# A change to a kernel

A Trainium2 kernel in Tile. Each change is traced through the code before it is run; then its result is given, and at the end why.

## The inputs

From the reference program:

~~~python
kernel_name = 'mk_cond_seq_d4_seqx_r4_e9a80c'
~~~

The reference program's inputs, by name, type and shape:

~~~text
x: float32 [4, 512, 288]
cond_1152: float32 [4, 288]
L0_cond_w_adaln: float32 [288, 1728]
L0_cond_b_adaln: float32 [1728]
L0_cond_w_qkv: float32 [288, 864]
L0_cond_b_qkv: float32 [864]
L0_cond_w_proj: float32 [288, 288]
L0_cond_b_proj: float32 [288]
L0_cond_w_gate: float32 [288, 4]
L0_cond_w1: float32 [4, 288, 1152]
L0_cond_b1: float32 [4, 1152]
L0_cond_w2: float32 [4, 1152, 288]
L0_cond_b2: float32 [4, 288]
L1_cond_W_qkv: float32 [288, 864]
L1_cond_b_qkv: float32 [864]
L1_cond_W_proj: float32 [288, 288]
L1_cond_b_proj: float32 [288]
L1_cond_W_fc1: float32 [288, 1152]
L1_cond_b_fc1: float32 [1152]
L1_cond_W_fc2: float32 [1152, 288]
L1_cond_b_fc2: float32 [288]
L1_cond_W_ada: float32 [288, 1728]
L1_cond_b_ada: float32 [1728]
L2_cond_P: float32 [288, 64]
L2_cond_W: float32 [2016, 288]
L2_cond_b: float32 [2016]
L3_cond_ln1_w: float32 [288]
L3_cond_ln1_b: float32 [288]
L3_cond_wq: float32 [288, 288]
L3_cond_wk: float32 [288, 288]
L3_cond_wv: float32 [288, 288]
L3_cond_wo: float32 [288, 288]
L3_cond_wo_b: float32 [288]
L3_cond_ln2_w: float32 [288]
L3_cond_ln2_b: float32 [288]
L3_cond_fc1_w: float32 [288, 1152]
L3_cond_fc1_b: float32 [1152]
L3_cond_fc2_w: float32 [1152, 288]
L3_cond_fc2_b: float32 [288]
L3_cond_ada_w: float32 [288, 1728]
L3_cond_ada_b: float32 [1728]
~~~

## The kernel

This version passes the check below. Parts that the changes do not touch are left out, as marked.

~~~python
from contextlib import ExitStack
import concourse.bass as bass
import concourse.tile as tile
from concourse import mybir
from concourse.masks import make_identity
from concourse._compat import with_exitstack
F32 = mybir.dt.float32
I32 = mybir.dt.int32
AF = mybir.ActivationFunctionType
ALU = mybir.AluOpType
AX = mybir.AxisListType
PSUM = bass.MemoryType.PSUM
B, T, C = 4, 512, 288
P = 128
NT = T // P
KC, CP = 3, 96
MC, RR = 2, 32
CR = (MC + 1) * P
H, D, DP = 16, 18, 32
NG, GH = 4, 4
HC = P // D
OR = 64
FF = 1152
NF = FF // P
FW = 3
E = 4
HB = B // 2
HT = HB * NT
SW = 256
NS = 2 * HB * T // SW + E - 1
# ... lines 31 to 36 stand in the diff
NTAYLOR = 8
WR = 256
TINY = 1e-37
@with_exitstack
def kernel_body(ctx: ExitStack, tc: tile.TileContext, a: dict, out: bass.AP):
    nc = tc.nc
    cst = ctx.enter_context(tc.tile_pool(name="cst", bufs=1))
    wt = ctx.enter_context(tc.tile_pool(name="wt", bufs=1))
    stream = ctx.enter_context(tc.tile_pool(name="stream", bufs=3))
    bgp = ctx.enter_context(tc.tile_pool(name="bgp", bufs=2))
    small = ctx.enter_context(tc.tile_pool(name="small", bufs=4))
    act = ctx.enter_context(tc.tile_pool(name="act", bufs=2))
    psum = ctx.enter_context(tc.tile_pool(name="psum", bufs=1, space=PSUM))
    banks = {"sc": 4, "de": 3}
    def bank(tag, name):
        return psum.tile([P, 512], F32, tag=tag, name=name, bufs=banks[tag])
    def misc(name):
        return bank("de", name)
    last = [None]
    def mm(*args, **kwargs):
        ins = nc.tensor.matmul(*args, **kwargs).ins
        if last[0] is not None:
            ordered(ins, last[0])
        last[0] = ins
# ... lines 61 to 68 left out
    queues = {nc.sync: "SP", nc.scalar: "ACT"}
    def take(engine, instruction):
        taken[engine] = instruction.ins
    def beside_of(engine, instruction):
        if engine in taken:
            ordered(instruction.ins, taken[engine])
    def in_turn(engine, instruction):
        beside_of(engine, instruction)
        take(engine, instruction)
    ident = cst.tile([P, P], F32, tag="ident", name="ident")
    make_identity(nc, ident)
# ... lines 80 to 83 left out
    earlier = cst.tile([P, E, E], F32, tag="earlier", name="earlier")
# ... lines 85 to 100 left out
    def counted(name, n, step, base=0, along=0):
        whole = act.tile([P, (MC + 1) * FW * P], I32, tag="rt", name=f"{name}i", bufs=1)
        nc.gpsimd.iota(
            whole[:, 0:n], pattern=[[step, n]], base=base, channel_multiplier=along
        )
        t = cst.tile([P, n], F32, tag=name, name=name)
        nc.gpsimd.tensor_copy(t, whole[:, 0:n])
        return t
    lanes = counted("lanes", P, 1)
    tiles = counted("tiles", 2 * NS1 + 1, P)
    slots = counted("slots", NS1, 1)
    fulls = counted("fulls", 2 * HB * T // SW, SW)
    rows3 = counted("rows3", FW, 1, along=FW)
    tokens = counted("tokens", 2 * HT, P, along=1)
    av = psum.tile([P, 512], F32, tag="av", name="av")
    nc.vector.memset(av, 0.0)
    maxima = []
    for n in range(2):
        m = cst.tile([P, NT, NG * DP], F32, tag=f"max{n}", name=f"max{n}")
        nc.gpsimd.memset(m, 0.0)
        maxima.append(m)
    cT = cst.tile([CP, KC, B], F32, tag="cT", name="cT")
    nc.sync.dma_start(cT, a["cT"])
    siluT = cst.tile([CP, KC, RR], F32, tag="siluT", name="siluT")
    nc.gpsimd.memset(siluT, 0.0)
    adab0 = small.tile([CP, 6, KC], F32, tag="short6", name="adab0s", bufs=1)
# ... lines 127 to 136 left out
    def full_chunks(dst, src, queue=nc.sync):
        f = 0
        while f < MC * P:
            n = min(P - f % P, CP - f % CP)
            beside_of(
                queues.get(queue),
                last_transfer(queue,
                    dst[f % P : f % P + n, f // P], src[f % CP : f % CP + n, f // CP]
# ... lines 145 to 147 left out
    def remainder(dst, src, rows, queue=nc.sync):
        for r in rows:
            beside_of(
# ... lines 151 to 156 left out
    def short_rows(dst, src, name, queue, got=None):
# ... lines 158 to 160 left out
        if not early:
            got = small.tile([CP, n, KC], F32, tag=f"short{n}", name=f"{name}s", bufs=1)
# ... lines 163 to 169 left out
    def rows_of(t, c, r, cols):
        rows = slice(0, P) if c < MC else slice(r * RR, (r + 1) * RR)
        return t[rows, c, cols]
    def runs(g):
        got = []
# ... lines 175 to 215 left out
    def matrix(t):
        return t[:, 0 : (MC + 1) * FW * P].rearrange("p (m n) -> p m n", m=MC + 1)
# ... lines 218 to 220 left out
        t = wt.tile([P, W1R], F32, tag="w1", name=f"w1_{l}_{n}", bufs=4)
        features(matrix(t), a[f"w1_{l}"][0, n])
        return t
    def second_weights(l):
        b1 = wt.tile([P, NF], F32, tag="b1", name=f"b1_{l}", bufs=2)
        w2 = []
        def part(n):
            f = slice(n * FW, (n + 1) * FW)
            w2.append(wt.tile([P, W2R], F32, tag="w2", name=f"w2_{l}_{n}", bufs=FW))
            to = w2[n][:, 0 : FW * C].rearrange("p (f c) -> p f c", c=C)
# ... lines 231 to 233 left out
        return b1, w2, [lambda n=n: part(n) for n in range(NF // FW)]
# ... lines 235 to 239 left out
    dram = ctx.enter_context(tc.tile_pool(name="dram", bufs=1, space=bass.MemoryType.DRAM))
    by_rows = [(0, 1)]
    gates, shifts, scales = {}, {}, {}
    def modulation(l):
        queue = nc.gpsimd
        bias = wt.tile([P, MC + 1, 6], F32, tag="adab", name=f"adab{l}", bufs=2)
        mod = wt.tile([P, 4, MC + 1, B], F32, tag="mod", name=f"mod{l}", bufs=2)
        gate = wt.tile([B, 2, C], F32, tag="gate", name=f"gate{l}", bufs=2)
        for i in range(2):
            gates[l, i] = dram.tile([B, C], F32, tag=f"gate{l}_{i}", name=f"gates{l}_{i}")
            if (l, i) in by_rows:
                for kept, n in ((shifts, "shift"), (scales, "scale")):
                    kept[l, i] = dram.tile([B, C], F32, tag=f"{n}{l}_{i}", name=f"{n}s{l}_{i}")
        def half(i):
            pieces, whole = [], l > 0 or i > 0
# ... lines 255 to 295 left out
            if (l, i) in by_rows:
                for q, kept in ((1, shifts[l, i]), (2, scales[l, i])):
                    r = slice(q * RR, q * RR + B)
                    for k in range(KC):
                        row = a[f"adab{l}"][:, 3 * i + q - 1, k : k + 1].rearrange("p k -> k p")
                        to = rows[r, k * CP : (k + 1) * CP]
# ... lines 302 to 327 left out
            sh, sc = mod[:, 2 * i, :, :], mod[:, 2 * i + 1, :, :]
# ... lines 329 to 345 left out
    def transposed(src, dst, name, evacuate, n=P):
        for kc in range(KC):
            yield T // 2
            ps = misc(f"{name}_{kc}")
            for t in range(NT):
                mm(
# ... lines 352 to 354 left out
                    is_transpose=True,
# ... lines 356 to 359 left out
    def moments(name, b, eps):
# ... lines 361 to 364 left out
        def step(t):
            beside_of("DVE", nc.vector.bn_stats(st[:, t, :], x[:, b * NT + t, :]))
            nc.vector.bn_aggr(mv[:, t, :], st[:, t, :])
            if t == NT - 1:
                nc.vector.tensor_scalar_add(ve, mv[:, :, 1], eps)
                ins = nc.gpsimd.tensor_tensor(rstd, ve, mhalf, ALU.pow)
# ... lines 371 to 373 left out
    def standardized(l, i, b, eps):
# ... lines 375 to 377 left out
        def scaled(t):
            def one(o, i):
# ... lines 380 to 393 left out
    def laid(xn, hT, l, i, b, mod):
        def evacuate(o, ps, kc):
            take(
                "ACT",
                nc.scalar.activation(
# ... lines 399 to 401 left out
                    bias=mod[:, 2 * i, kc, b : b + 1],
# ... lines 403 to 407 left out
        return pool.tile([P, MC + 1, T], F32, tag="hT", name=name)
# ... lines 409 to 412 left out
        row = gates[l, i][b : b + 1, :]
# ... lines 414 to 447 left out
        w, _ = dots(k, m[0:n, k:C], v[0:n, 0 : C - k], n)
# ... lines 449 to 453 left out
    def reflections():
# ... lines 455 to 464 left out
        ps = bank("de", "psback")
        nc.tensor.matmul(ps[0:RK, 0:C], lhsT=back, rhs=pT[:, 0:C], start=True, stop=True)
        nc.vector.tensor_copy(pT[:, 0:C], ps[0:RK, 0:C])
        for k in range(RK):
            n = RK - k
            def one(name):
# ... lines 471 to 474 left out
            rest, ins = dots(k, tail, tail, n)
# ... lines 476 to 492 left out
    def subspace():
        nc.gpsimd.memset(uT[0:RK], 0.0)
        nc.gpsimd.tensor_copy(uT[0:RK, 0:RK], ident[0:RK, 0:RK])
        kept = dram.tile([RK, C + 2], F32, tag="kept", name="kept")
# ... lines 497 to 514 left out
    def exponential():
        flat = dram.tile([B, RK * RK], F32, tag="flat", name="flat")
        parts, side = RK * RK // WR, 3
        bias = bgp.tile([side * RR, WR], F32, tag="rbias", name="rbias", bufs=1)
        nc.gpsimd.memset(bias, 0.0)
        for first in range(0, parts, side):
            ns = range(first, min(first + side, parts))
            pieces = []
            for q, n in enumerate(ns):
# ... lines 524 to 526 left out
                to = bias[q * RR : q * RR + B]
# ... lines 528 to 567 left out
        ps = turned_round("psup", up)
# ... lines 569 to 586 left out
        ps = turned_round("psm", m)
# ... lines 588 to 619 left out
    inside = [False]
    def tick(both=False):
# ... lines 622 to 624 left out
    def attention(l, w, mod, eps, feed, ticks, hT=None, then=None, also=()):
        name = f"a{l}"
        groups = [(b, g) for b in range(B) for g in range(NG)]
        inside[0] = True
        with ExitStack() as es:
            pool = es.enter_context(tc.tile_pool(name=name, bufs=2))
            hTs, xns, vs, qks, raws, outs, gbs = {}, {}, {}, {}, {}, {}, {}
# ... lines 632 to 738 left out
            def shift(r):
                ps = misc(f"{name}sh{r}")
                m = maxima[r % 2]
                for t in range(NT):
                    mm(
# ... lines 744 to 746 left out
                        is_transpose=True,
# ... lines 748 to 762 left out
            def collect(r):
                b, g = groups[r]
                raw = raws.pop(r)
                if g == 0:
                    for n in ("o", "r"):
                        outs[b, n] = pool.tile(
# ... lines 769 to 781 left out
            def invert(r):
# ... lines 783 to 785 left out
                one = pool.tile([GH, T], F32, tag="one", name=f"{name}one{r}", bufs=1)
# ... lines 787 to 834 left out
            def others(r):
                jobs, steps = {}, [[] for _ in range(2 * NT)]
# ... lines 837 to 867 left out
                if g == 0 and b > 1:
                    jobs["X"] = project(b - 2, 1)
                if r >= feed.loads_from and (r + 1) % feed.loads_every == 0:
                    for k in feed.loads_at:
                        if loads:
                            steps[k].append(loads.pop(0))
                for when, k, step in also:
                    if when == r:
                        steps[k].append(step)
                if r == n - 1:
                    while loads:
                        steps[6].append(loads.pop(0))
                    spaced(feed.begin())
                return jobs, feed.beside(r, jobs, pieces, spaced), steps
            def work_off(jobs, pieces):
                for one in pieces:
                    if one in jobs:
                        next(jobs[one], None)
            def places_of_first():
                for f in range(NF):
                    q = f * feed.width % T
                    if q == 0:
                        n = f * feed.width // T
                        tag = f"qk{n % 2}" if n < 4 else "p"
                        t = pool.tile([P, T], F32, tag=tag, name=f"{name}f{f}", bufs=tags[tag])
                    yield t[:, q : q + feed.width]
# ... lines 894 to 896 left out
            if hT is None:
                xns[0] = at_once(standardized(l, 0, 0, eps))
                first.insert(0, activations(0))
            else:
                hTs[0] = hT
# ... lines 902 to 904 left out
            def started(jobs):
                for kind, job in jobs.items():
                    if kind != "R":
                        next(job)
            jobs, _, steps = others(0)
            jobs["X"], jobs["Y"] = values(0, 0), values(0, 2)
            started(jobs)
            for t, pieces in enumerate(("QQQQ", "QQQQQ", "XXXXX", "YYYYY")):
# ... lines 913 to 915 left out
                work_off(jobs, pieces)
# ... lines 917 to 919 left out
            for r in range(1, n):
                jobs, pieces, steps = others(r)
                started(jobs)
                if r == NG and then is not None:
                    beside.insert(0, then)
                for k in range(gaps):
# ... lines 926 to 934 left out
                    work_off(jobs, pieces.get(k, ""))
                    if k == gaps - 1:
                        for kind, job in jobs.items():
# ... lines 938 to 940 left out
                    some = ticks if r < feed.sorts_from else ticks // 2
                    if k % 2 and (k + 3) % (gaps // some) == 0:
                        tick()
            jobs, _, steps = others(n)
            jobs["A"] = feed.activations()
            started(jobs)
            for k in range(NT + 1):
# ... lines 948 to 951 left out
                work_off(jobs, feed.last_pieces[k])
# ... lines 953 to 959 left out
            inside[0] = False
            hidden = feed.first(places_of_first())
            next(hidden)
            sums(n - 1, 2)
            sums(n - 1, 3)
            drain(hidden)
# ... lines 966 to 969 left out
            rest = feed.third()
            for _ in range(feed.ahead):
                next(rest)
            for t in range(NT // 2):
                drain(project(B - 1, t))
            drain(rest)
    def drain(work):
        for _ in work:
            pass
    def add_gated(y, g, tt, name):
        t = act.tile([P, C], F32, tag="gated", name=name, bufs=3)
        nc.vector.tensor_mul(t, y, g)
# ... lines 982 to 988 stand in the diff
        ahead = 3 * NF
        def __init__(self, name, items):
            self.name, self.items = name, items
            self.hms, self.its, self.streamed = {}, {}, 0
            self.alone = True
        def loads(self, l):
            w1, second = [], []
            self.weights = w1, second
            def first(n):
                w1.append(matrix(first_weights(l, n)))
            def rest(n):
                if n == 0:
                    b1, w2, parts = second_weights(l)
                    second.extend([b1, w2])
                    self.parts = parts
                self.parts[n]()
            parts = range(NF // FW)
            return [lambda n=n: first(n) for n in parts] + [lambda n=n: rest(n) for n in parts]
        def beside(self, r, jobs, pieces, spaced):
            return pieces
        def went(self, columns):
            self.streamed += 0 if self.alone else columns
# ... lines 1011 to 1025 stand in the diff
            for r, (i, f) in enumerate(chunks):
# ... lines 1027 to 1033 stand in the diff
                        stop=(c == MC - 1),
                    )
                    self.went(self.width)
                    yield
# ... lines 1038 to 1048 stand in the diff
                ps = bank("de", f"{self.name}o{i}_{t}")
                for f in range(NF):
                    mm(
                        ps[:, 0:C],
                        lhsT=hm[f][:, t * P : (t + 1) * P],
                        rhs=w2(f),
                        start=(f == 0),
                        stop=(f == NF - 1),
                    )
                    self.went(C)
                    if f == NF - 1:
                        self.contract(i, t, ps[:, 0:C])
                    yield
        def first(self, places):
            self.its[0] = self.ready(0)
            self.places = places
            self.hms[0] = [next(places) for _ in range(4)]
            yield from self.hidden([(0, f) for f in range(4)])
        def second(self):
            self.hms[0] += list(self.places)
            yield from self.hidden([(0, f) for f in range(4, 8)])
            yield from self.hidden([(0, 8)])
        def third(self):
            yield from self.contraction(0)
        def breathe(self):
            pass
        def others(self, pool):
            chunks = [(i, f) for i in range(1, self.items) for f in range(NF)]
            tiles = self.width // P
            jobs = []
            self.alone = False
            def run(n):
                while jobs and n > 0:
                    next(jobs[0][1])
                    self.breathe()
                    jobs[0][2] -= 1
# ... lines 1085 to 1104 stand in the diff
    class Dense(Feed):
        pace = 1000
        def __init__(self, l, mod, eps, func, store):
            super().__init__(f"f{l}", B)
            self.l, self.mod = l, mod
            self.eps, self.func, self.store = eps, func, store
            self.b2 = wt.tile([P, C], F32, tag="b2", name=f"{self.name}b2", bufs=2)
            nc.sync.dma_start(self.b2, a[f"b2_{l}"].partition_broadcast(P))
            self.hTs, self.gbs = {}, {}
# ... lines 1114 to 1116 left out
        def activations(self, b=0):
            self.hTs[b] = turned(f"{self.name}hT{b}")
            yield from laid(self.xn, self.hTs[b], self.l, 1, b, self.mod)
        def ready(self, b):
            self.gbs[b] = gate_of(self.l, 1, b)
            w1, (b1, w2) = self.weights
            def bias(f):
                return b1[:, f : f + 1]
            return self.hTs.pop(b), w1, bias, lambda f: row_of(w2, f), self.func
        def event(self, b, f):
            if b + 1 < B and f == 2:
                for step in self.begin(b + 1):
                    step()
            if b + 1 < B and f == 5:
                yield from self.activations(b + 1)
# ... lines 1132 to 1134 left out
            take("DVE", nc.vector.tensor_add(y, ps, self.b2))
            nc.vector.tensor_mul(y, y, self.gbs[b])
            nc.gpsimd.tensor_add(x[:, tt, :], x[:, tt, :], y)
            if self.store:
                nc.sync.dma_start(out[b, t * P : (t + 1) * P, :], x[:, tt, :])
        def finish(self):
            with ExitStack() as es:
# ... lines 1142 to 1148 stand in the diff
        ahead = 14
# ... lines 1150 to 1164 stand in the diff
                return [wt.tile([P] + shape, dtype, tag=f"{tag}{h}", name=f"{tag}{h}") for h in (0, 1)]
            self.rank, self.cw = pair("rank", [HT, E]), pair("cw", [HT, E])
            self.place, self.two = pair("place", [2, HT], I32), pair("two", [2, HT])
            self.wrow, self.token = pair("wrow", [NS1, FW], I32), pair("token", [2 * NS1], I32)
            self.erow = pair("erow", [NS1], I32)
            self.left = wt.tile([P, 5, E], F32, tag="left", name="left")
            self.starts = wt.tile([P, 2 * E + 1], F32, tag="starts", name="starts")
            self.listed = wt.tile([P, 2 * NS], F32, tag="listed", name="listed")
            self.routing = self.sorting()
        def loads(self, l):
            w1c = self.w1c.rearrange("(e p n) c -> e p n c", e=E, n=FW)
            got = [lambda: features(self.wg[:, :, 0:E], a["wgate"])]
            def copied(dst, src):
                got.append(lambda: nc.sync.dma_start(dst, src))
            for e in range(E):
                w1 = a[f"w1_{l}"][e].rearrange("n q k c -> q n k c")
                f = 0
                while f < MC * P:
                    n = min(P - f % P, CP - f % CP)
# ... lines 1184 to 1194 stand in the diff
        def modulated(self, b):
# ... lines 1196 to 1202 stand in the diff
                    t = (self.pool or act).tile(
                        [P, C],
                        F32,
                        tag="mrow" if self.pool else "gated",
                        name=f"{name}{n}",
                        bufs=2 if self.pool else 3,
                    )
                    row = kept[self.l, 1][b : b + 1, :]
                    beside_of("SP", nc.sync.dma_start(t, row.partition_broadcast(P)))
                    rows[n] = t
            def scaled(t):
                o, i = xm[:, t, 0:C], x[:, b * NT + t, :]
                beside_of(
                    "DVE",
                    nc.vector.scalar_tensor_tensor(
                        o, i, mv[:, t, 0:1], rows["sc"], ALU.subtract, ALU.mult
                    ),
                )
# ... lines 1221 to 1232 stand in the diff
        def ranked(self, b):
            name = f"{self.name}r{b}"
            xm, h = self.xb, b // HB
            turn = self.scratch(f"{name}T")
            whole = turn[:, 0 : MC * T].rearrange("p (m t) -> p m t", m=MC)
            rest = turn[:, MC * T : MC * T + P]
            for c in range(MC):
                ps = misc(f"{name}t{c}")
                for t in range(NT):
                    mm(
                        ps[:, t * P : (t + 1) * P],
                        lhsT=xm[:, t, c * P : (c + 1) * P],
                        rhs=ident,
                        is_transpose=True,
# ... lines 1247 to 1249 left out
                take("ACT", nc.scalar.copy(whole[:, c, :], ps))
                yield
            ps = misc(f"{name}t{MC}")
            for t in range(NT):
                mm(
                    ps[t * RR : (t + 1) * RR, 0:P],
                    lhsT=xm[:, t, MC * P : C],
                    rhs=ident,
# ... lines 1258 to 1260 left out
            take("ACT", nc.scalar.copy(rest, ps[:, 0:P]))
            yield
            ps = misc(f"{name}l")
            for c in range(MC + 1):
                for t in range(NT):
                    mm(
                        ps[t * RR : (t + 1) * RR, 0:P],
                        lhsT=rows_of(self.wg, c, t, slice(0, RR)),
                        rhs=whole[:, c, t * P : (t + 1) * P]
                        if c < MC
                        else rest[t * RR : (t + 1) * RR, :],
# ... lines 1272 to 1278 left out
            mm(ps[:, 0:P], lhsT=lT, rhs=ident, is_transpose=True, start=True, stop=True)
            lg = small.tile([P, NT, E], F32, tag="lg", name=f"{name}lg", bufs=2)
            nc.vector.tensor_copy(lg, ps[:, 0:P].rearrange("p (t e) -> p t e", e=RR)[:, :, 0:E])
            q = slice(b % HB * NT, (b % HB + 1) * NT)
            yield from choose(name, lg, self.rank[h][:, q, :], self.cw[h][:, q, :])
        def placed(self, h):
# ... lines 1285 to 1297 left out
            mm(ps[:, 0 : n + E], lhsT=ones, rhs=flat, start=True, stop=False)
            sels = sel.rearrange("p t e -> p (t e)")
            mm(ps[:, 0:n], lhsT=upper, rhs=sels, start=False, stop=True)
# ... lines 1301 to 1306 left out
            def slots_of(o, v, n):
                over = t3("over", [E, 2 * HB * T // SW])[:, :, 0:n]
                shape = [P, E, n]
                nc.vector.tensor_tensor(
                    over,
                    v.unsqueeze(2).to_broadcast(shape),
                    fulls[:, 0:n].unsqueeze(1).to_broadcast(shape),
# ... lines 1314 to 1316 left out
            def before(o, v):
                prior = t3("prior", [E, E])
                nc.vector.tensor_mul(prior, earlier, v.unsqueeze(1).to_broadcast(wide4))
# ... lines 1320 to 1323 left out
            if h == 0:
                taken, a_ = t3("taken", [E]), t3("a", [E])
                nc.vector.tensor_scalar_add(left, count, 1.0 - SW)
                slots_of(used, left, HB * T // SW)
# ... lines 1328 to 1330 left out
                nc.vector.scalar_tensor_tensor(left, taken, -float(SW), count, ALU.mult, ALU.add)
                slots_of(g, left, HB * T // SW)
                before(starts[:, 0:E], g)
                nc.vector.tensor_scalar(
                    a_, at, float(NF0), float(SW), ALU.min, ALU.mult
                )
                nc.vector.tensor_scalar_mul(b, taken, float(SW))
                nc.vector.tensor_scalar(
                    d, starts[:, 0:E], float(NF0), float(SW), ALU.add, ALU.mult
# ... lines 1340 to 1343 left out
            else:
# ... lines 1345 to 1349 left out
                nc.vector.tensor_add(
                    starts[:, E : 2 * E], at, self.starts[:, 2 * E :].to_broadcast([P, E])
# ... lines 1352 to 1354 left out
            def each(v):
                return v.unsqueeze(1).to_broadcast([P, HT, E])
# ... lines 1357 to 1372 left out
            nc.vector.tensor_tensor(
                past,
                slots[:, 0:ns].unsqueeze(2).to_broadcast([P, ns, nf]),
                firsts[:, 1 : nf + 1].unsqueeze(1).to_broadcast([P, ns, nf]),
# ... lines 1377 to 1384 left out
            nc.vector.scalar_tensor_tensor(
                self.wrow[h][:, 0:ns, :],
                e.unsqueeze(2).to_broadcast([P, ns, FW]),
                float(P * FW),
                rows3.unsqueeze(1).to_broadcast([P, ns, FW]),
# ... lines 1390 to 1392 left out
            if h == 0:
                nc.vector.scalar_tensor_tensor(
                    la, starts[:, 0:E], float(SW), left, ALU.mult, ALU.add
                )
                nc.vector.scalar_tensor_tensor(lb, g, float(SW), left, ALU.mult, ALU.subtract)
# ... lines 1398 to 1400 left out
                nc.vector.tensor_sub(lk, total.to_broadcast([P, E]), lk)
                nc.vector.tensor_scalar_mul(lk, lk, float(SW))
            yield
            wide = act.tile([P, NT, CR], F32, tag="xn", name=f"{name}w", bufs=1)
# ... lines 1405 to 1408 left out
            inside = wide[:, n * (m + 1) : n * (2 * m + 1)].rearrange("p (n m) -> p n m", n=n)
            flat = two.rearrange("p j t -> p (j t)")
            nc.vector.tensor_tensor(
                past,
                flat.unsqueeze(2).to_broadcast([P, n, m + 1]),
                tiles[:, 0 : m + 1].unsqueeze(1).to_broadcast([P, n, m + 1]),
# ... lines 1415 to 1419 left out
            nc.vector.tensor_sub(inside, past[:, :, 0:m], past[:, :, 1 : m + 1])
            for j in range(2):
                o = inside[:, j * HT : (j + 1) * HT, :]
                own = tokens[:, h * HT : (h + 1) * HT]
                nc.vector.tensor_mul(o, o, own.unsqueeze(2).to_broadcast([P, HT, m]))
            def lanes_of(k):
                hot = self.scratch(f"{name}h{k}")[:, 0 : HT * P]
                hot = hot.rearrange("p (t m) -> p t m", t=HT)
                nc.vector.tensor_tensor(
                    hot,
                    lane[:, k * HT : (k + 1) * HT].unsqueeze(2).to_broadcast([P, HT, P]),
                    lanes.unsqueeze(1).to_broadcast([P, HT, P]),
# ... lines 1432 to 1435 left out
            if h == 0:
                for n in range(FW):
                    self.first_part(0, n)
                self.first_part(1, 0)
                for n in range(FW):
# ... lines 1441 to 1443 left out
            for k in range(2):
                for t in range(HT):
                    mm(
                        ps[:, 0:m],
                        lhsT=hot[:, t, :],
                        rhs=inside[:, k * HT + t, :],
# ... lines 1450 to 1456 left out
            if h == 0:
                take("DVE", nc.vector.tensor_copy(self.listed, ps[:, 0:m]))
                nc.vector.tensor_copy(self.token[0][:, 0 : 2 * NF0], self.listed[:, 0 : 2 * NF0])
            else:
                rest = self.listed[:, 2 * NF0 :]
                take("DVE", nc.vector.tensor_add(self.token[1][:, 0:k], ps[:, 0:k], rest))
                nc.vector.tensor_copy(self.token[1][:, k:], ps[:, k:m])
# ... lines 1464 to 1470 stand in the diff
            for b in range(HB):
                yield from self.ranked(b)
            yield from self.placed(0)
        def beside(self, r, jobs, pieces, spaced):
            if r == 10:
                loaded, steps = self.modulated(0)
                loaded()
# ... lines 1478 to 1489 left out
            if more:
                jobs["R"] = self.routing
# ... lines 1492 to 1498 left out
                    dst, None, table, bass.IndirectOffsetOnAxis(row, 0)
                ),
            )
        def slot(self, i):
            return (0, i) if i < NF0 else (1, i - NF0)
        def first_part(self, i, n):
# ... lines 1505 to 1512 stand in the diff
        def second_part(self, i, n):
            pool = self.pool if i % 2 else wt
            t = pool.tile([P, W2R], F32, tag="w2", name=f"{self.name}w2_{i}_{n}", bufs=FW)
            h, s = self.slot(i)
            self.gathered(t, self.w2c, self.wrow[h][:, s, n : n + 1])
            self.w2s.setdefault(i, []).append(t)
            if n == 0:
                b2 = self.b2s[i] = wt.tile([P, C], F32, tag="b2", name=f"{self.name}b2_{i}", bufs=2)
# ... lines 1521 to 1527 stand in the diff
                k = s * SW // P + t
                self.gathered(xs[:, t, :], self.xm[h], self.token[h][:, k : k + 1])
            return [lambda t=t: one(t) for t in range(SW // P)]
        def activations(self, i=0):
            xs = self.xss.pop(i)
            hT = self.hTs[i] = turned(f"{self.name}hT{i}")
            for c in range(MC + 1):
                yield
# ... lines 1536 to 1565 stand in the diff
            take("DVE", nc.vector.tensor_add(y, y, self.b2s[i]))
            for h, n in ((0, 0), (1, NF0)):
                row = (i - n) * SW + t * P
                if 0 <= row < (NS, NS1)[h] * SW:
                    take("SP", nc.sync.dma_start(self.eo[h][row : row + P, :], y))
            if t == SW // P - 1:
                self.w2s.pop(i)
                self.b2s.pop(i)
        def fetched(self, h, t):
# ... lines 1575 to 1580 left out
            if t % NT == 0:
                self.gb[t // NT] = gate_of(self.l, 1, h * HB + t // NT)
        def combined(self, h, t):
            tt = h * HT + t
            y, c, g = self.ys[:, t % 2], self.two[h][:, :, t : t + 1], self.gb[t // NT]
            def weighted(j):
                ins = nc.vector.scalar_tensor_tensor(
# ... lines 1588 to 1602 left out
        def event(self, i, f):
            for step in self.plan.pop((i, f), ()):
                step()
            return
            yield
        def finish(self, l, mod, eps, loads):
            def at(i, f, *steps):
                self.plan.setdefault((i, f), []).extend(steps)
            def piece():
                next(self.routing)
            def second_half():
                for b in range(HB, B):
                    yield from self.ranked(b)
                yield from self.placed(1)
            def combining(h, t):
                steps = []
                first = lambda: (steps.extend(self.combined(h, t)), steps[0]())
# ... lines 1620 to 1627 left out
            for n, load in enumerate(loads):
                at(NS // 2 + n, 4, load)
            def gather(i):
                self.gathers = []
                if i + 1 in (2, NF0):
                    self.gathers += self.tokens_of(i + 1)
                for n in range(FW):
                    if i < last:
                        self.gathers.append(lambda n=n: self.first_part(i + 1, n))
                    self.gathers.append(lambda n=n: self.second_part(i, n))
                self.urgent = len(self.gathers) - 1
                if i + 2 <= last and i + 2 != NF0:
                    two = []
                    self.gathers += [
                        lambda: (two.extend(self.tokens_of(i + 2)), two[0]()),
# ... lines 1643 to 1645 left out
            def gathered(left):
                while len(self.gathers) > left():
# ... lines 1648 to 1654 left out
            rest = {}
            def rows_of_batch(b):
                loaded, rest[b] = self.modulated(b)
                loaded()
            def two_of(b):
                for step in rest[b][0:2]:
                    step()
                rest[b] = rest[b][2:]
            def placed():
                while self.fine:
# ... lines 1665 to 1668 left out
            b0, b1 = (lambda: two_of(HB)), (lambda: two_of(HB + 1))
            self.fine = [
                b0, b0, b0, b0, lambda: None,
                piece, piece, lambda: both(piece, lambda: rows_of_batch(HB + 1)),
                piece, lambda: both(b1, piece), lambda: both(b1, piece),
                b1, b1, lambda: None,
# ... lines 1675 to 1769 left out
    for _ in range(2):
# ... lines 1771 to 1779 left out
    hT, also = feed.finish(1, mod, 1e-6, loads)
# ... lines 1781 to 1795 left out
    hT = turned("a3hT0")
    drain(laid(xn, hT, 3, 0, 0, mod))
# ... lines 1798 to 1808 left out
def _layout(i):
# ... lines 1810 to 1828 left out
    def mlp(l, w1, b1, w2, b2):
        w1 = w1.reshape(-1, KC, CP, NF // FW, FW * P).transpose(0, 3, 2, 1, 4)
# ... lines 1831 to 1882 left out
~~~

## The check

Each version is built for the chip and then run in the instruction-level simulator with its race detector on. The run must end, and the outputs must be finite and agree with the reference within bounds. A version can fail by a data race, a semaphore race, a deadlock, NaN or inf, wrong values, a read of memory that it has not written, or a refusal by the build. The simulator fills memory that was never written with NaN and refuses most reads of bytes that still belong to an earlier tile. Tile gives a tile its slot at its first write; tiles of one tag take their slots in the order in which the code first writes them, while other ready work may be reordered; a deadlock over slots is found when the kernel is built. The race detector takes semaphore waits and drains, with what follows from them, as order. Queue order serves between TensorE's matmuls and transposes, except in the row-tile case below; on another engine it does not order a compute instruction's write after an earlier compute instruction's read, whatever the distance. It also counts as data races, when nothing orders them, two engines on one PSUM bank and 32-partition quadrant, reads included; two matmuls from different row tiles of one tiling mode into one bank and quadrant; and two Pool instructions in which different Q7 cores both read or both write the same 16 partitions, the cores being counted from each operand's start partition. A wait on an engine's compute instruction covers its earlier compute instructions. Most reads of SBUF or PSUM bytes last written under another tensor's name are refused, padding included.

## Change 1, to the kernel above

~~~diff
--- before.py
+++ after.py
@@ -31,6 +31,7 @@
 NF0 = 2 * HB * T // SW - (E - 1)
 NS1 = 2 * B * T // SW + E - 1 - NF0
 W1R = (MC + 1) * FW * P + FW
+W1E = (MC * FW + 1) * P + FW
 W2R = FW * C
 RK = 64
 NSQ = 16
@@ -982,7 +983,7 @@
         nc.gpsimd.tensor_add(x[:, tt, :], x[:, tt, :], t)
     class Feed:
         pace, both = 1200, False
-        width = T
+        width, together = T, GH
         loads_from, loads_every, loads_at = 3, 2, (6,)
         sorts_from = B * NG
         last_pieces = ("AAAA", "XXX", "XX", "", "")
@@ -1011,15 +1012,25 @@
             if self.streamed >= self.pace:
                 self.streamed -= self.pace
                 tick(self.both)
+        def rest(self, i, f, r):
+            w1 = self.its[i][1]
+            return rows_of(w1[f // FW], MC, r, slice(f % FW * P, (f % FW + 1) * P))
         def hidden(self, chunks):
-            ps = [bank("sc", f"{self.name}h{i}_{f}") for i, f in chunks]
+            n = min(len(chunks), GH)
+            whole = [bank("sc", f"{self.name}h{i}_{f}") for i, f in chunks[0:n]]
+            if len(chunks) > n:
+                whole.append(av)
+                n += 1
+            ps = []
+            for r in range(len(chunks)):
+                q = r // n * self.width
+                ps.append(whole[r % n][:, q : q + self.width])
             for r, (i, f) in enumerate(chunks):
-                hT, w1 = self.its[i][0:2]
                 mm(
-                    ps[r][:, 0 : self.width],
-                    lhsT=rows_of(w1[f // FW], MC, r, slice(f % FW * P, (f % FW + 1) * P)),
-                    rhs=rows_of(hT, MC, r, slice(0, self.width)),
-                    start=True,
+                    ps[r],
+                    lhsT=self.rest(i, f, r % GH),
+                    rhs=rows_of(self.its[i][0], MC, r % GH, slice(0, self.width)),
+                    start=(r < n),
                     stop=False,
                 )
             yield
@@ -1027,7 +1038,7 @@
                 hT, w1, b1, _, func = self.its[i]
                 for c in range(MC):
                     mm(
-                        ps[r][:, 0 : self.width],
+                        ps[r],
                         lhsT=w1[f // FW][:, c, f % FW * P : (f % FW + 1) * P],
                         rhs=hT[:, c, 0 : self.width],
                         start=False,
@@ -1038,11 +1049,14 @@
                 take(
                     "ACT",
                     nc.scalar.activation(
-                        self.hms[i][f], ps[r][:, 0 : self.width], func, bias=b1(f)
+                        self.hms[i][f], ps[r], func, bias=b1(f)
                     ),
                 )
-            for i, f in chunks:
-                yield from self.event(i, f)
+                if self.together == NF:
+                    yield from self.event(i, f)
+            if self.together < NF:
+                for i, f in chunks:
+                    yield from self.event(i, f)
         def contraction(self, i):
             hm, w2 = self.hms.pop(i), self.its.pop(i)[3]
             for t in range(self.width // P):
@@ -1085,20 +1099,24 @@
                     n -= 1
                     if jobs[0][2] == 0:
                         jobs.pop(0)
-            for k in range(0, len(chunks), 4):
-                for i, f in chunks[k : k + 4]:
+            for k in range(0, len(chunks), self.together):
+                group = chunks[k : k + self.together]
+                for i, f in group:
                     if f == 0:
                         while jobs and jobs[0][0] <= i - 2:
                             run(1)
                         self.its[i] = self.ready(i)
                         hm = pool.tile([P, NF, self.width], F32, tag="hm", name=f"{self.name}hm{i}")
                         self.hms[i] = [hm[:, n, :] for n in range(NF)]
-                for _ in self.hidden(chunks[k : k + 4]):
+                for _ in self.hidden(group):
                     self.breathe()
-                for i, f in chunks[k : k + 4]:
+                for i, f in group:
                     if f == NF - 1:
                         jobs.append([i, self.contraction(i), tiles * NF])
-                if jobs:
+                if self.together == NF:
+                    while jobs and jobs[0][0] < group[0][0]:
+                        run(1)
+                elif jobs:
                     left = max(1, NF * (jobs[0][0] + 1) // 4 - k // 4)
                     run(-(-jobs[0][2] // left))
             run(len(chunks) * tiles)
@@ -1142,7 +1160,7 @@
                 self.others(es.enter_context(tc.tile_pool(name=self.name, bufs=2)))
     class Experts(Feed):
         pace, both = 1500, True
-        width = SW
+        width, together = SW, NF
         loads_from, loads_every, loads_at = 2, 1, (0, 2, 4, 6)
         sorts_from = 10
         last_pieces = ("XXX", "XX", "", "AAA", "")
@@ -1150,15 +1168,15 @@
         def __init__(self, l, eps):
             super().__init__(f"e{l}", NF0 + NS1)
             self.l, self.eps = l, eps
-            self.w1s, self.w2s, self.b2s, self.xss, self.hTs = {}, {}, {}, {}, {}
+            self.w1s, self.w2s, self.b2s, self.xss, self.hTs, self.rests = {}, {}, {}, {}, {}, {}
             self.wg = wt.tile([P, MC + 1, RR], F32, tag="wg", name="wg")
             nc.gpsimd.memset(self.wg, 0.0)
             self.pool, self.plan, self.gb = None, {}, {}
             def kept(tag, shape):
                 return dram.tile(shape, F32, tag=tag, name=tag)
-            self.w1c = kept("w1c", [E * P * FW, W1R])
+            self.w1c = kept("w1c", [E * P * FW, W1E])
             self.w2c = a[f"w2_{l}"].rearrange("e p (n f) c -> (e p n) (f c)", f=FW)
-            self.xm = [kept(f"xm{h}", [(h + 1) * HB * T, C]) for h in range(2)]
+            self.xm = [kept(f"xm{h}", [(h + 1) * HB * T, CR]) for h in range(2)]
             self.eo = [kept(f"eo{h}", [n * SW, C]) for h, n in enumerate((NS, NS1))]
             self.fine, self.gathers, self.since = [], [], 0
             def pair(tag, shape, dtype=F32):
@@ -1184,11 +1202,15 @@
                     c = slice(f // P * FW * P, (f // P + 1) * FW * P)
                     copied(w1c[e, f % P : f % P + n, :, c], w1[f % CP : f % CP + n, :, f // CP, :])
                     f += n
-                for r in range(P // RR):
-                    c = slice(MC * FW * P, (MC + 1) * FW * P)
-                    copied(w1c[e, r * RR : (r + 1) * RR, :, c], w1[CP - RR : CP, :, KC - 1, :])
+                for n in range(FW):
+                    for r in range(P // RR):
+                        j = (r - n * FW) % (P // RR) % FW
+                        copied(
+                            w1c[e, r * RR : (r + 1) * RR, n, MC * FW * P : W1E - FW],
+                            w1[CP - RR : CP, n, KC - 1, j * P : (j + 1) * P],
+                        )
                 copied(
-                    w1c[e, :, :, (MC + 1) * FW * P :],
+                    w1c[e, :, :, W1E - FW :],
                     a[f"b1_{l}"][e].rearrange("p (n c) -> p n c", n=FW),
                 )
             return got
@@ -1196,7 +1218,7 @@
             name = f"{self.name}m{b}"
             mv, rstd, steps = moments(name, b, self.eps)
             xm = act.tile([P, NT, CR], F32, tag="xn", name=name, bufs=1)
-            self.xb = xm[:, :, 0:C]
+            self.xb = xm
             rows = {}
             def loaded():
                 for n, kept in (("sh", shifts), ("sc", scales)):
@@ -1221,12 +1243,16 @@
                 nc.vector.scalar_tensor_tensor(
                     o, o, rstd[:, t : t + 1], rows["sh"], ALU.mult, ALU.add
                 )
+                nc.vector.tensor_copy(
+                    xm[:, t, C:CR].rearrange("p (r f) -> p r f", f=RR),
+                    xm[:, t, MC * P : C].unsqueeze(1).to_broadcast([P, P // RR - 1, RR]),
+                )
                 if t == NT - 1:
                     h, q = b // HB, slice(b % HB * T, (b % HB + 1) * T)
                     for k in range(h, 2):
                         r = slice(h * HB * T + q.start, h * HB * T + q.stop)
                         to = self.xm[k][r, :].rearrange("(t p) c -> p t c", p=P)
-                        beside_of("SP", nc.sync.dma_start(to, xm[:, :, 0:C]))
+                        beside_of("SP", nc.sync.dma_start(to, xm))
             return loaded, steps + [lambda t=t: scaled(t) for t in range(NT)]
         def scratch(self, name):
             return act.tile([P, (MC + 1) * FW * P], F32, tag="rt", name=name, bufs=1)
@@ -1464,7 +1490,7 @@
             if h == 0:
                 xs = act.tile([P, NT, CR], F32, tag="xn", name=f"{self.name}x01", bufs=1)
                 for i in range(2):
-                    for one in self.tokens_of(i, xs[:, 2 * i : 2 * i + 2, 0:C]):
+                    for one in self.tokens_of(i, xs[:, 2 * i : 2 * i + 2, :]):
                         one()
             yield
         def sorting(self):
@@ -1505,8 +1531,12 @@
             inside = i == 0 or i % 2 == 1 or n == 0
             pool = wt if inside else self.pool
             t = pool.tile(
-                [P, W1R], F32, tag="w1", name=f"{self.name}w1_{i}_{n}", bufs=4 if inside else 2
-            )
+                [P, W1R if inside else W1E],
+                F32,
+                tag="w1",
+                name=f"{self.name}w1_{i}_{n}",
+                bufs=4 if inside else 2,
+            )[:, 0:W1E]
             h, s = self.slot(i)
             self.gathered(t, self.w1c, self.wrow[h][:, s, n : n + 1])
             self.w1s.setdefault(i, []).append(t)
@@ -1521,7 +1551,7 @@
                 self.gathered(b2, a[f"b2_{self.l}"], self.erow[h][:, s : s + 1])
         def tokens_of(self, i, xs=None):
             if xs is None:
-                xs = self.pool.tile([P, SW // P, C], F32, tag="xs", name=f"{self.name}xs{i}")
+                xs = self.pool.tile([P, SW // P, CR], F32, tag="xs", name=f"{self.name}xs{i}")
             h, s = self.slot(i)
             self.xss[i] = xs
             def one(t):
@@ -1536,30 +1566,30 @@
                 ps = misc(f"{self.name}xt{i}_{c}")
                 for t in range(SW // P):
                     q = slice(t * P, (t + 1) * P)
-                    outs = [(slice(0, P), slice(c * P, (c + 1) * P))]
-                    if c == MC:
-                        outs = [
-                            (slice(r * RR, (r + 1) * RR), slice(MC * P, C)) for r in range(P // RR)
-                        ]
-                    for o, f in outs:
-                        mm(
-                            ps[o, q],
-                            lhsT=xs[:, t, f],
-                            rhs=ident,
-                            is_transpose=c < MC,
-                            start=True,
-                            stop=True,
-                        )
+                    f = slice(c * P, (c + 1) * P)
+                    mm(
+                        ps[:, q],
+                        lhsT=xs[:, t, f],
+                        rhs=ident,
+                        is_transpose=True,
+                        start=True,
+                        stop=True,
+                    )
                 take("ACT", nc.scalar.copy(hT[:, c, 0:SW], ps[:, 0:SW]))
         def begin(self, b=0):
             return []
         def ready(self, i):
             w1, w2 = self.w1s.pop(i), self.w2s.setdefault(i, [])
             def bias(f):
-                n = (MC + 1) * FW * P + f % FW
+                n = W1E - FW + f % FW
                 return w1[f // FW][:, n : n + 1]
-            parts = [matrix(t) for t in w1]
+            parts = [
+                t[:, 0 : MC * FW * P].rearrange("p (m n) -> p m n", m=MC) for t in w1
+            ]
+            self.rests[i] = w1
             return self.hTs.pop(i), parts, bias, lambda f: row_of(w2, f), AF.Gelu_apprx_tanh
+        def rest(self, i, f, r):
+            return self.rests[i][f // FW][r * RR : (r + 1) * RR, MC * FW * P : W1E - FW]
         def contract(self, i, t, ps):
             y = act.tile([P, C], F32, tag="gated", name=f"{self.name}r{i}_{t}", bufs=3)
             take("ACT", nc.scalar.copy(y, ps))
~~~

### Trace

1. Hunks in order.
 - Adds `W1E = (MC * FW + 1) * P + FW` = 899, against W1R = 1155.
 - `Feed.together = GH` (4); Experts get `together = NF` (9).
 - `rest()` and `hidden()`: bank choice becomes `whole[r % n]` with a column offset, plus the PSUM tile `av`. `start=(r < n)`; row tile `r % GH`.
 - Accumulating matmuls and the activation use `ps[r]`; events move inside the chunk loop for Experts.
 - `others()`: groups of `together`, and contractions one item behind.
 - Experts: `w1c` is W1E wide, `xm` is CR wide, and the remainder of w1 is packed one chunk per row tile.
 - `modulated`: a replicating copy into C:CR, and a full-width store.
 - The `x01` slice, `first_part` width, `xs` width, transposes in `activations`, `ready` and `rest`.

2. Sizes. B=4, T=512, SW=256, so HB=2, NS = 2048/256+3 = 11, NF0 = 5, NS1 = 16+3-5 = 14, and there are 19 items. NF=9, MC=2, C=288, CR=384. The widened `xs` costs 2·96·4 = 768 bytes per buffer. The pool's `w1` tile shrinks by 256·4 = 1024 bytes. Both have two buffers, so the pool shrinks by 512 bytes. PSUM stays at sc 4 + de 3 + av 1 = 8 banks. Space closes.

3. Remainder packing: do stored weights meet the row tile that reads them? The load puts chunk `j = (r - n * FW) % 4 % 3` of part n at rows 32r. For f = 3n+k the reader uses r = f%4, so (r-3n)%4 = k and j = k. f=0: r=0, n=0, j=0. f=5: r=1, n=1, (1-3)%4 = 2, j=2. f=8: r=0, n=2, (0-6)%4 = 2, j=2. In `second`, chunks (0,4..7) have list positions 0..3, which equal f%4, and chunk 8 alone has r=0. All agree. Columns 768:896 are the remainder and 896:899 the bias, as `W1E - FW` gives in the load and in `ready`.

4. Replicated tokens. The copy writes `xm[:, t, C:CR]` viewed as (3, 32) from `xm[:, t, 256:288]` broadcast over three: 96 elements on each side, disjoint, on VectorE in SBUF. It follows the second `scalar_tensor_tensor` that writes 0:C; the read-after-write on one engine needs a semaphore, which Tile emits for tracked accesses. The store of full `xm` comes after t=3. In `activations`, columns 256:384 of a gathered row transpose to 128 partitions, four copies of the remainder at 0, 32, 64 and 96, as `rows_of(..., MC, r, ...)` expects. `ranked` still names `MC * P : C` explicitly. Every byte gathered into `xs` was stored first. Closed.

5. The gathered w1 tile. `[:, 0:W1E]` of a W1R or W1E tile receives a W1E row; `ready` views 0:768 as (2, 384), and `w1[f // FW][:, c, ...]` lies inside. Widths match at both ends. Legal.

6. Group order in `others`. Groups start at item 1. After hidden(i), `while jobs and jobs[0][0] < group[0][0]` finishes contraction i-1. For i=1 there is only job 1, not below 1. For i=2 job 1 runs out. For i=18 job 17 does, and the final `run` clears 18. `hm` has two buffers: item i+1's is created after contraction i-1 has been written out. The `w2` tiles of i+2, whose pool and slots are those of i, are gathered from events of a later group than contraction i. No cycle over slots shows in the printed lines.

7. Accumulation bits in `hidden` for Experts. n = 4, then `av` makes 5. Placement: r=0..4 on banks sc0..sc3, av, columns 0:256; r=5..8 on sc0..sc3, columns 256:512. For r<5 `start=True` clears the bank's bits. The first matmul of r=5 has `start=False` on sc0, finds clear bits in columns 256:512 and overwrites. The PSUM page of the Trainium skill allows exactly this when columns are disjoint and the flag is only on the first matmul issued there. The later c=0,1 matmuls accumulate. Values hold if the first matmuls run one after another.

8. Which row tiles write each bank? The first matmul has `lhsT=self.rest(i, f, r % GH)`: 32 rows starting at 32·(r%4), 128 columns, output on all 128 partitions.
 - sc0: r=0 in row tile 0, r=5 in row tile 1 (5%4).
 - sc1: r=1 in tile 1, r=6 in tile 2.
 - sc2: r=2 in tile 2, r=7 in tile 3.
 - sc3: r=3 in tile 3, r=8 in tile 0.
 - av: r=4 in tile 0 only.
 Each sc bank therefore takes writes from two different row tiles of one 32-row tiling mode, in all four quadrants. The former loop had four chunks, four banks and one row tile per bank.

9. Does anything order r=0 before r=5? The operands are all from SBUF and the nine matmuls are issued in one loop with no reader between them; the evacuating `nc.scalar.activation` comes only after the `yield`. The same-tile successor of r=0 is r=4 (tile 0, bank av). That orders r=0 before r=4, but r=5 is in tile 1 and follows r=1 there, so r=4 to r=5 is again a step across row tiles. No full-array matmul stands between them. TensorE order is queue order, which the check does not accept across row tiles. The Trainium skill's PSUM page states that different row tiles cannot access one bank at the same time, that software must synchronise them, and that two such writes into one bank and quadrant raise the collision error.

10. Could `mm` supply the order? It calls `ordered(ins, last[0])`, whose body is left out. It is applied to every consecutive pair of matmuls issued through `mm`, row tiles included, and the same helper puts marked DVE and SP instructions behind the last one taken on that engine. Nothing printed shows a semaphore wait in it. Tile itself gives two TensorE instructions on one PSUM tile queue order only, and row tiles are the stated exception. Disjoint columns do not help, since the conflict is by bank and quadrant. The suspicion stands: r=0/r=5, r=1/r=6, r=2/r=7 and r=3/r=8 race for every item from 1 on.

11. The 128-row matmuls after the `yield`, against the 32-row ones, are of another tiling mode, so they are not this kind of pair. ScalarE reading chunk 0 in sc0 while chunk 5's matmuls write sc0 is a pair of two engines on one bank in one tile, which Tile serialises.

12. `av` as scratch. It was cleared once by `nc.vector.memset(av, 0.0)`, and attention code between the marks uses it. After the experts its 128 partitions hold finite pre-activations in columns 0:256. If layer 3 relied on zeros in padding partitions, it would now read other finite numbers. The deciding lines are left out, so this stays secondary.

13. Weighing. The packing, replication, widths, bits and slot order close. The row-tile pairs of step 8 are there on every schedule, built without complaint, and met at item 1 in `others`, before any later use of `av`. The forecast is a data race by PSUM bank conflict between matmuls r and r+5. The remaining doubt is the unseen `ordered`, which might carry a wait.

Verdict before the run: it fails with a data race (chance of passing: 14 in 100).

### Result

The version failed with a data race.

~~~text
PsumBankConflict: PSUM bank conflict (core 0): PE WRITE(e0h1_0_4305) and the earlier PE WRITE(e0h1_0_4305) both use PSUM bank 7, partitions 0-31, and nothing orders them: the earlier instruction is PE instruction #1287 and engine PE is only synchronized with PE instructions through #1286. PSUM collision: two Tensor Engine matmuls from different row tiles (stationary operands at SBUF partitions 0 and 32, tiling mode 32x128) write the same PSUM bank quadrant (partitions 0-127 and 0-127) without ordering. The PE array runs different row tiles of one tiling mode concurrently; on trn2 this is NRT error 1004 (PSUM_COLLISION) at 4 or more fp32 columns per matmul and silently wrong sums at 1-2 columns.
Prior Instruction I-4309 :  PE Matmult wait:S[Activation_49]>=347 out=[dt.float32@e0h1_0_4305_set:[[512, 128], [1, 256]]] in=[dt.float32@e0hT1_4291_set+1024:[[1536, 32], [1, 256]], dt.float32@e0w1_1_0_3793_set+768:[[1155, 32], [1, 128]]] start_tensor_calc=True stop_tensor_calc=False tile_size=(32, 128) tile_position=(0, 0) 
Current Instruction I-4314 :  PE Matmult out=[dt.float32@e0h1_0_4305_set+256:[[512, 128], [1, 256]]] in=[dt.float32@e0hT1_4291_set+50176:[[1536, 32], [1, 256]], dt.float32@e0w1_1_1_4274_set+37728:[[1155, 32], [1, 128]]] start_tensor_calc=False stop_tensor_calc=False tile_size=(32, 128) tile_position=(32, 0) 
~~~

## Trying a fix

Steps 8 and 9 found this fault. The message names the pair r=0/r=5 of item 1, `e0h1_0_4305`, bank 7: tile_position (0, 0) against (32, 0), the latter at offset +256. A repair must give both chunks of a bank one row tile. `r % GH` as the second bank index matches `self.rest(i, f, r % GH)`.

~~~diff
--- before.py
+++ after.py
@@ -1025,5 +1025,6 @@
             for r in range(len(chunks)):
                 q = r // n * self.width
-                ps.append(whole[r % n][:, q : q + self.width])
+                bank_of = r if r < n else r % GH
+                ps.append(whole[bank_of][:, q : q + self.width])
             for r, (i, f) in enumerate(chunks):
                 mm(
~~~

Chunks 5, 6, 7 and 8 now go to sc1, sc2, sc3 and sc0, whose first chunks use the same row tiles 1, 2, 3 and 0; `av` keeps chunk 4 alone. Each second half stays at columns 256:512, after the one matmul that clears the bits, so the sums hold and no bank is added. Packing is unchanged. The doubt left is what the first fault may have hidden: `av` left with other values for layer 3, and the moved events in left-out code. Chance of passing: 76 in 100.

The patched version stopped with an error in the simulator.

~~~text
RuntimeError: I-4356: start=False matmul into e0h1_1_4306 outside an open accumulation group in that PSUM bank (none started, already stopped, or the data belongs to another group): missing start=True?
~~~

### A second try, on top of the first

The race of the first try is gone, and a second fault that it hid now shows: accumulation groups in a shared bank. `e0h1_1_4306` holds chunk 1 in columns 0:256 and chunk 5 in 256:512. Remainder r=1 opens the group with `start=True` and r=5 joins it. Chunk 1's matmul at `c == MC - 1` then stops it, so chunk 5's c=0 matmul, `start=False`, finds no open group; I-4356 is likely that one. `start=(r < n)` with one stop per chunk set this off, and chunks 6, 7 and 8 repeat it. A repair can give each chunk its own group. Issuing the late remainders at r == n with `start=True`, once the earlier chunks are stopped, does so; delaying the stop would leave ScalarE reading an open group.

~~~diff
--- before.py
+++ after.py
@@ -1027,14 +1027,19 @@
                 bank_of = r if r < n else r % GH
                 ps.append(whole[bank_of][:, q : q + self.width])
-            for r, (i, f) in enumerate(chunks):
-                mm(
-                    ps[r],
-                    lhsT=self.rest(i, f, r % GH),
-                    rhs=rows_of(self.its[i][0], MC, r % GH, slice(0, self.width)),
-                    start=(r < n),
-                    stop=False,
-                )
+            def remainders(part):
+                for q in part:
+                    j, e = chunks[q]
+                    mm(
+                        ps[q],
+                        lhsT=self.rest(j, e, q % GH),
+                        rhs=rows_of(self.its[j][0], MC, q % GH, slice(0, self.width)),
+                        start=True,
+                        stop=False,
+                    )
+            remainders(range(n))
             yield
             for r, (i, f) in enumerate(chunks):
+                if r == n:
+                    remainders(range(n, len(chunks)))
                 hT, w1, b1, _, func = self.its[i]
                 for c in range(MC):
~~~

Each bank now has one open group at a time. At r == n chunks 0 to 4 are stopped; the four late remainders go to four banks, each clearing bits but no data, and their c=0 and c=1 matmuls add and stop. Tile makes them wait for ScalarE's reads of those banks. Dense groups never reach r == n, and no space is added. The risks are the unprinted loop header, which likely binds `r` as before, the values left in `av`, and left-out event code. Chance of passing: 77 in 100.

The patched version passed the check.

The run confirms that neither the race nor the group error is left and that the values, `av` included, agree; the patched version was not run on a chip. The patch removes the race, which a chip would meet. Opening a group for each late chunk answers the simulator's group rule; the bits alone already gave right sums. It gives up issuing all nine remainder matmuls together: the last four now wait for earlier chunks of their banks to be evacuated. Bank choice and late issue passed only together, so neither alone is proven. The first try said that a repair must give both chunks of a bank one row tile, which is too strict: a semaphore wait between the two matmuls serves as well. The late remainders wait for ScalarE's read of the earlier chunk in their bank, and that read waits for the earlier chunk's matmuls. The second try called the loop header unprinted, but it is printed, in the kernel and in that try's diff, as `for r, (i, f) in enumerate(chunks):`, so how `r` is bound was no risk.

## Why change 1 failed

The deciding rule for the race is in the Trainium skill's PSUM page and in the message: row tiles of one tiling mode run concurrently and may not write one bank and quadrant unsynchronised. Tile gives two TensorE writes to one PSUM tile queue order only when no other engine's access stands between them. Previously `chunks[k : k + 4]` gave each bank one chunk and one row tile.

The second fault has its own rule, which the simulator's message states: under the simulator's group check, a `start=False` matmul needs an open accumulation group in its bank. Of the causes that the message lists, the code points to "already stopped": the stop of the first chunk closed the group that the second chunk had joined. One chunk per bank used to guarantee this. By the same page `last_mm` has no observable effect on trn2, so this stop alone would change no sum there.

The race is another matter. A chip would be harmed: the page measures error 1004 at 4 or more columns, and these write 256 (this kernel: not run on a chip).

The trace in hindsight. Steps 8 and 9 decided it: banks repeat every 5 chunks, row tiles every 4.

Step 7 holds for the bits, but its question was too narrow: the simulator also follows which group is open in a bank, and `stop=(c == MC - 1)` once per chunk closed a group that two chunks shared. The race hid this until the first try.

Step 10 rested on the unseen body of `ordered`; "nothing orders them" settles it. Step 2's two buffers for `xs` and step 6's timing of the `w2` gathers also rest on lines left out. Step 12's doubt about `av` is settled for the simulator only: the patched version still writes chunk 4 of each group of nine to `av` and passes.

To carry over. When matmul outputs are repacked so that several share a PSUM bank, tabulate bank and row tile for each index: if the bank period is not a multiple of the row-tile period, different row tiles can meet in one bank, and disjoint columns or TensorE queue order do not protect them. Either one row tile per bank or a semaphore wait between the two does. Then, for the simulator, follow start and stop per bank, not only per output: a stop for one output can close the group that another still needs.
